# A change to a kernel

A Trainium2 kernel in Tile for eight cores. Each change is traced through the code before it is run; then its result is given, and at the end why.

## The inputs

From the reference program:

~~~python
kernel_name = 'mk_prb_d1_jaxref_r8_f9694c'
~~~

The reference program's inputs, by name, type and shape, before any split over the cores:

~~~text
L0_attn_inp: bfloat16 [1, 1024, 256]
L0_attn_rms_w: bfloat16 [256]
L0_attn_w_qkv: bfloat16 [256, 6144]
L0_attn_k_pos: bfloat16 [32, 64, 64]
L0_attn_v_pos: bfloat16 [32, 64, 64]
L0_attn_kc_w: bfloat16 [32, 64, 64, 64]
L0_attn_kc_b: bfloat16 [32, 64]
L0_attn_vc_w: bfloat16 [32, 64, 64, 64]
L0_attn_vc_b: bfloat16 [32, 64]
L0_attn_mem_kv: bfloat16 [2, 32, 4, 64]
L0_attn_w_comb: bfloat16 [256, 96]
L0_attn_b_comb: bfloat16 [96]
L0_attn_w_out: bfloat16 [2048, 256]
L0_ffn_w1: bfloat16 [1024, 256]
L0_ffn_b1: bfloat16 [1024]
L0_ffn_w2: bfloat16 [256, 1024]
L0_ffn_b2: bfloat16 [256]
~~~

## The kernel

This version passes the check below.

~~~python
from concourse import mybir
import concourse.bass as bass
BF = mybir.dt.bfloat16
F32 = mybir.dt.float32
ACT = mybir.ActivationFunctionType
ALU = mybir.AluOpType
AX = mybir.AxisListType
ET = mybir.EngineType
NB = 8
NEG = -1.0e30
SCALE = 64 ** (-0.5)
LN_EPS = 1e-5
RMS_EPS = 1.1920929e-07
def input_shard_spec():
    a = ("core_a", "core_b", "hbm")
    return {
        "L0_attn_inp": (None, a, None),
        "L0_attn_k_pos": (a, None, None),
        "L0_attn_v_pos": (a, None, None),
        "L0_attn_kc_w": (a, None, None, None),
        "L0_attn_kc_b": (a, None),
        "L0_attn_vc_w": (a, None, None, None),
        "L0_attn_vc_b": (a, None),
        "L0_attn_w_comb": (None, a),
        "L0_attn_b_comb": (a,),
        "L0_attn_w_out": (a, None),
        "L0_ffn_w1": (a, None),
        "L0_ffn_b1": (a,),
        "L0_ffn_w2": (None, a),
    }
def kernel(tc, ins, outs):
    nc = tc.nc
    ins = {k: v[(slice(None),) * len(v.shape)] for k, v in ins.items()}
    out = outs[0][0]
    groups = [list(range(8))]
    with tc.sbuf_pool(name="const", bufs=1) as cp, \
         tc.sbuf_pool(name="work", bufs=3) as wp, \
         tc.psum_pool(name="ps_s", bufs=3) as ps_s, \
         tc.psum_pool(name="ps_t", bufs=2) as ps_t, \
         tc.psum_pool(name="ps_m", bufs=3) as ps_m, \
         tc.manual_schedule(engines={ET.PE, ET.Activation, ET.DVE, ET.Pool, ET.SP}):
        def T(shape, dt, name):
            return cp.tile(shape, dt, name=name)
        def bank(tag, dt=F32, name="bank"):
            pool = {"s": ps_s, "t": ps_t, "m": ps_m}[tag]
            return pool.tile([128, 512] if dt == F32 else [128, 1024], dt, name=name, tag="b" + tag)
        def misc(dt=F32, name="misc"):
            return bank("m", dt, name)
        xt = T([128, 256], BF, "xt")
        nc.sync.dma_start(out=xt[:], in_=ins["L0_attn_inp"][0])
        wconv = T([128, 2, 2, 64, 64], BF, "wconv")
        def conv_load(kv, hh, r, j, pieces):
            n = 64 // pieces
            nm = ("L0_attn_kc_w", "L0_attn_vc_w")[kv]
            nc.sync.dma_start(out=wconv[64 * r:64 * r + 64, kv, hh, n * j:n * j + n],
                              in_=ins[nm][2 * hh + r, n * j:n * j + n].rearrange("o i t -> i o t"))
        conv_load(0, 0, 0, 0, 4)
        conv_load(0, 0, 0, 1, 4)
        rmsw = T([128, 256], BF, "rmsw")
        nc.scalar.dma_start(out=rmsw[:], in_=ins["L0_attn_rms_w"].partition_broadcast(128))
        w1 = T([128, 256], BF, "w1")
        w2 = T([128, 2, 128], BF, "w2")
        nc.gpsimd.dma_start(out=w1[:], in_=ins["L0_ffn_w1"])
        nc.gpsimd.dma_start(out=w2[:], in_=ins["L0_ffn_w2"].rearrange("(c p) f -> p c f", p=128))
        ident = T([128, 128], BF, "ident")
        nc.gpsimd.memset(ident[:], 1.0)
        nc.gpsimd.affine_select(out=ident[:], in_=ident[:], pattern=[[1, 128]], compare_op=ALU.is_equal,
                                fill=0.0, base=0, channel_multiplier=-1)
        pid = nc.sync.partition_id()
        wqk = T([128, 2, 2, 256], BF, "wqk")
        wv = T([128, 2, 268], BF, "wv")
        wsrc = ins["L0_attn_w_qkv"].rearrange("(c p) n -> p c n", p=128)
        for s in range(2):
            nc.sync.dma_start(out=wqk[:, :, s], in_=wsrc[:, :, bass.ds(pid * 256 + 2048 * s, 256)])
        nc.sync.dma_start(out=wv[:, :, 0:256], in_=wsrc[:, :, bass.ds(pid * 256 + 4096, 256)])
        pos = T([64, 2, 4, 64], BF, "pos")
        nc.sync.dma_start(out=pos[:, 0], in_=ins["L0_attn_k_pos"].rearrange("h t i -> t h i"))
        nc.sync.dma_start(out=pos[:, 1], in_=ins["L0_attn_v_pos"].rearrange("h t i -> t h i"))
        nc.gpsimd.dma_start(out=wv[:, :, 256:268], in_=ins["L0_attn_w_comb"].rearrange("(c p) n -> p c n", p=128))
        b1 = T([128, 1], BF, "b1")
        nc.gpsimd.dma_start(out=b1[:], in_=ins["L0_ffn_b1"].rearrange("(p o) -> p o", o=1))
        bcomb = T([128, 12], BF, "bcomb")
        nc.gpsimd.dma_start(out=bcomb[:], in_=ins["L0_attn_b_comb"].partition_broadcast(128))
        cb = T([128, 2, 2, 2, 64], BF, "cb")
        nc.vector.memset(cb[:], 0.0)
        cbe = T([128, 32], BF, "cbe")
        nc.vector.memset(cbe[:], 0.0)
        nc.vector.memset(cbe[:, 0:16], 1.0)
        for r in range(2):
            for j in range(2 if r == 0 else 0, 4):
                conv_load(0, 0, r, j, 4)
        conv_load(0, 1, 0, 0, 1)
        conv_load(0, 1, 1, 0, 1)
        wout = T([128, 2, 256], BF, "wout")
        nc.sync.dma_start(out=wout[:], in_=ins["L0_attn_w_out"].rearrange("(c p) n -> p c n", p=128))
        conv_load(1, 0, 0, 0, 1)
        conv_load(1, 0, 1, 0, 1)
        b2 = T([128, 256], BF, "b2")
        nc.sync.dma_start(out=b2[:], in_=ins["L0_ffn_b2"].partition_broadcast(128))
        conv_load(1, 1, 0, 0, 1)
        conv_load(1, 1, 1, 0, 1)
        wz = T([128, 512], BF, "wz")
        nc.vector.memset(wz[:], 0.0)
        def warm(n, cols=512):
            wm = bank("s", F32, "wm")
            for _ in range(n):
                nc.tensor.matmul(wm[:, 0:cols], wz[:, 0:128], wz[:, 0:cols], start=True, stop=True,
                                 skip_group_check=True)
        warm(8)
        paya = T([128, 2, 128], BF, "paya")
        payb = T([128, 130], F32, "payb")
        asum = payb[:, 128:130]
        st = T([128, 6], F32, "st")
        mv = T([128, 2], F32, "mv")
        rr = T([128, 2], F32, "rr")
        xw = T([128, 256], F32, "xw")
        xr = T([128, 256], BF, "xr")
        xn = T([128, 256], BF, "xn")
        nc.vector.bn_stats(out=st[:], in_=xt[:])
        nc.vector.bn_aggr(out=mv[:], in_=st[:])
        nc.vector.tensor_scalar(out=rr[:, 0:1], in0=mv[:, 1:2], scalar1=1.0 + RMS_EPS,
                                scalar2=RMS_EPS * LN_EPS, op0=ALU.mult, op1=ALU.add)
        nc.vector.tensor_scalar(out=rr[:, 1:2], in0=mv[:, 1:2], scalar1=LN_EPS, scalar2=None, op0=ALU.add)
        nc.vector.reciprocal(out=rr[:], in_=rr[:])
        nc.scalar.activation(out=rr[:], in_=rr[:], func=ACT.Sqrt)
        nc.vector.scalar_tensor_tensor(out=xw[:], in0=xt[:], scalar=mv[:, 0:1], in1=rmsw[:],
                                       op0=ALU.subtract, op1=ALU.mult)
        nc.vector.tensor_scalar(out=xr[:], in0=xw[:], scalar1=rr[:, 0:1], scalar2=None, op0=ALU.mult)
        tpx = misc(BF, "tpx")
        for c in range(2):
            nc.tensor.transpose(tpx[:, 128 * c:128 * c + 128], xr[:, 128 * c:128 * c + 128], ident[:])
        nc.scalar.copy(out=paya[:].rearrange("p c t -> p (c t)"), in_=tpx[:, 0:256])
        nc.vector.tensor_scalar(out=xn[:], in0=xt[:], scalar1=mv[:, 0:1], scalar2=rr[:, 1:2],
                                op0=ALU.subtract, op1=ALU.mult)
        nc.vector.tensor_reduce(out=asum[:, 0:1], in_=w1[:], axis=AX.X, op=ALU.add, apply_absolute_value=True)
        nc.vector.tensor_reduce(out=asum[:, 1:2], in_=w2[:].rearrange("p c f -> p (c f)"), axis=AX.X, op=ALU.add,
                                apply_absolute_value=True)
        tpn = misc(BF, "tpn")
        for c in range(2):
            nc.tensor.transpose(tpn[:, 128 * c:128 * c + 128], xn[:, 128 * c:128 * c + 128], ident[:])
        nc.scalar.copy(out=payb[:, 0:128].bitcast(BF), in_=tpn[:, 0:256])
        alla = T([128, 8, 2, 128], BF, "alla")
        allb = T([128, 8, 130], F32, "allb")
        warm(6)
        gpre = T([128, 1], F32, "gpre")
        nc.scalar.activation(out=gpre[:], in_=wz[:, 0:1], func=ACT.Gelu)
        with tc.collective(replica_groups=groups, shared_outs=[alla[:], allb[:]], sems=2) as cc:
            ra, rb = cc.sems
            cc.remote_dma_broadcast_einops(alla[:].rearrange("p r c t -> p r (c t)"),
                                           paya[:].rearrange("p c t -> p (c t)"), remote_sem=ra,
                                           repeat="R p f -> S p R f")
            cc.remote_dma_broadcast_einops(allb[:], payb[:], remote_sem=rb, repeat="R p f -> S p R f")
            cc.wait_inc(ra, 16, acquire=[alla[:]])
            cc.wait_inc(rb, 16, acquire=[allb[:]])
        for kv, nm in ((0, "L0_attn_kc_b"), (1, "L0_attn_vc_b")):
            for r in range(2):
                nc.gpsimd.dma_start(out=cb[64 * r:64 * r + 1, kv, :, 0, :],
                                    in_=ins[nm].rearrange("(h r) o -> r h o", r=2)[r:r + 1])
        cmask = T([128, NB, 4, 16], BF, "cmask")
        nc.gpsimd.memset(cmask[:], 0.0)
        for r in range(2):
            nc.gpsimd.affine_select(out=cmask[64 * r:64 * r + 64], in_=cmask[64 * r:64 * r + 64],
                                    pattern=[[-2, NB], [0, 4], [1, 16]], compare_op=ALU.is_ge,
                                    fill=NEG, base=-r, channel_multiplier=0)
        ng = [T([128, 128], BF, f"ng{i}") for i in range(3)]
        for t in ng:
            nc.vector.memset(t[:], 0.0)
        erow = T([128, 2, 128], BF, "erow")
        nc.vector.memset(erow[:], 0.0)
        for p in range(4):
            nc.vector.memset(erow[32 * p:32 * p + 1, p % 2], -1.0)
        onesf = T([128, 128], F32, "onesf")
        nc.vector.memset(onesf[:], 1.0)
        vaug = T([128, NB, 2, 130], BF, "vaug")
        nc.vector.memset(vaug[:, :, :, 0:130:129], 1.0)
        ckbd = T([128, 2, 2, 2, 16], BF, "ckbd")
        nc.vector.memset(ckbd[:], 0.0)
        cvbd = T([128, 2, 2, 16], BF, "cvbd")
        nc.vector.memset(cvbd[:], 0.0)
        cvW = T([128, 2, 256], BF, "cvW")
        nc.vector.memset(cvW[:], 0.0)
        smask = T([128, 2, 128], BF, "smask")
        nc.gpsimd.memset(smask[:], 0.0)
        nc.gpsimd.affine_select(out=smask[:, 0], in_=smask[:, 0], pattern=[[1, 128]],
                                compare_op=ALU.is_ge, fill=NEG, base=0, channel_multiplier=-1)
        nc.gpsimd.affine_select(out=smask[:, 1], in_=smask[:, 1], pattern=[[-1, 128]],
                                compare_op=ALU.is_ge, fill=NEG, base=0, channel_multiplier=1)
        scr = T([128, 2, 128], BF, "scr")
        selz = T([128, 2, 4, 16], BF, "selz")
        nc.gpsimd.memset(selz[:], 1.0)
        nc.gpsimd.affine_select(out=selz[:], in_=selz[:], pattern=[[-16, 2], [-32, 4], [-1, 16]],
                                compare_op=ALU.is_equal, fill=0.0, base=0, channel_multiplier=1)
        posT = T([128, 2, 2, 64], BF, "posT")
        qT = T([128, 2, 1024], BF, "qT")
        kT = T([128, 2, 1024], BF, "kT")
        kvp = T([128, 2, 2, 64, 16], BF, "kvp")
        gz = T([128, NB, 12], F32, "gz")
        def proj(s_, hh, tags):
            dst = (qT, kT)[s_]
            res = []
            for g in range(2):
                ps = bank(tags[g], F32, "pj")
                for c in range(2):
                    nc.tensor.matmul(ps[:], wqk[:, c, s_, 128 * hh:128 * hh + 128], alla[:, 4 * g:4 * g + 4, c, :],
                                     start=(c == 0), stop=(c == 1))
                nc.scalar.copy(out=dst[:, hh, 512 * g:512 * g + 512], in_=ps[:])
                res.append(ps)
            return res
        def put_kvp(kv, hh, g, n, ps):
            nc.vector.tensor_tensor(out=kvp[:, kv, hh, :, 8 * g:8 * g + n], in0=ps.rearrange("p (n t) -> p t n", t=64),
                                    in1=posT[:, kv, hh].unsqueeze(2).broadcast_to([128, 64, n]), op=ALU.add)
        def kvp_v(hh):
            tv_ = misc(BF, "tv")
            for b in range(NB):
                nc.tensor.transpose(tv_[:, 128 * b:128 * b + 128], vaug[:, b, hh, 1:129], ident[:])
            put_kvp(1, hh, 0, 16, tv_[:])
        def vnat(bp):
            pv = misc(F32, "pvb")
            for i in range(2):
                for c in range(2):
                    nc.tensor.matmul(pv[:, 256 * i:256 * i + 256], alla[:, 2 * bp + i, c, :], wv[:, c, 0:256],
                                     start=(c == 0), stop=(c == 1))
            nc.scalar.copy(out=vaug[:, 2 * bp:2 * bp + 2, :, 1:129].rearrange("p b h d -> p (b h) d"),
                           in_=pv[:].rearrange("p (a d) -> p a d", d=128))
        def gz_mm():
            pg = misc(F32, "pg")
            for b in range(NB):
                for c in range(2):
                    nc.tensor.matmul(pg[:, 12 * b:12 * b + 12], alla[:, b, c, :], wv[:, c, 256:268],
                                     start=(c == 0), stop=(c == 1))
            nc.vector.tensor_tensor(out=gz[:], in0=pg[:, 0:96].rearrange("p (b g) -> p b g", b=NB),
                                    in1=bcomb[:].unsqueeze(1).broadcast_to([128, NB, 12]), op=ALU.add)
        as2 = T([128, 2], F32, "as2")
        thr = T([128, 2, 2], F32, "thr")
        w1T = T([128, 2, 128], BF, "w1T")
        w2T = T([128, 2, 128], BF, "w2T")
        gT = T([128, 1024], BF, "gT")
        def thr_mm():
            nc.vector.tensor_reduce(out=as2[:], in_=allb[:, :, 128:130].rearrange("p r s -> p s r"), axis=AX.X,
                                    op=ALU.add)
            pthr = misc(F32, "pthr")
            nc.tensor.matmul(pthr[:, 0:2], onesf[:], as2[:], start=True, stop=True)
            nc.vector.tensor_scalar(out=thr[:, 0], in0=pthr[:, 0:2], scalar1=1.0 / 262144, scalar2=1e-8,
                                    op0=ALU.mult, op1=ALU.max)
            nc.vector.tensor_scalar(out=thr[:, 1], in0=thr[:, 0], scalar1=-0.5, scalar2=None, op0=ALU.mult)
            nc.vector.tensor_scalar(out=thr[:, 0], in0=thr[:, 0], scalar1=0.5, scalar2=None, op0=ALU.mult)
            los, wts = [], []
            ww = (w1[:], w2[:].rearrange("p c f -> p (c f)"))
            for i in range(2):
                lo = wp.tile([128, 256], BF, name="lo")
                nc.vector.tensor_scalar(out=lo[:], in0=ww[i], scalar1=thr[:, 1, i:i + 1], scalar2=None, op0=ALU.is_lt)
                los.append(lo)
            for i in range(2):
                wt = wp.tile([128, 256], BF, name="wt")
                nc.vector.scalar_tensor_tensor(out=wt[:], in0=ww[i], scalar=thr[:, 0, i:i + 1], in1=los[i][:],
                                               op0=ALU.is_gt, op1=ALU.subtract)
                wts.append(wt)
            return wts
        def ternary_t(wts):
            tpw = misc(BF, "tpw")
            for i in range(2):
                for c in range(2):
                    nc.tensor.transpose(tpw[:, 256 * i + 128 * c:256 * i + 128 * c + 128],
                                        wts[i][:, 128 * c:128 * c + 128], ident[:])
            nc.vector.tensor_copy(out=w1T[:].rearrange("p c f -> p (c f)"), in_=tpw[:, 0:256])
            nc.vector.tensor_copy(out=w2T[:].rearrange("p c f -> p (c f)"), in_=tpw[:, 256:512])
        def ffn_h(g):
            ph = bank("t", F32, "ph")
            for c in range(2):
                nc.tensor.matmul(ph[:], w1T[:, c], allb[:, 4 * g:4 * g + 4, 64 * c:64 * c + 64].bitcast(BF),
                                 start=(c == 0), stop=(c == 1))
            nc.scalar.activation(out=gT[:, 512 * g:512 * g + 512], in_=ph[:], func=ACT.Gelu, bias=b1[:])
        gth = T([128, NB, 12], F32, "gth")
        gl = T([128, NB * 4], F32, "gl")
        gv = gth[:].rearrange("p b (h g) -> p (b h) g", g=3)
        def gates():
            nc.scalar.activation(out=gth[:], in_=gz[:], func=ACT.Tanh, scale=0.5)
            nc.vector.tensor_scalar(out=gth[:], in0=gth[:], scalar1=0.5, scalar2=0.5, op0=ALU.mult, op1=ALU.add)
            nc.vector.tensor_tensor(out=gl[:], in0=gv[:, :, 0], in1=gv[:, :, 1], op=ALU.add)
        csk = T([128, 4, 2, 64], F32, "csk")
        csv_ = T([128, 4, 2, 64], BF, "csv")
        def conv(kv, hh, tags="mm"):
            cps = [bank(t, F32, "cps") for t in tags]
            for r in range(2):
                nc.tensor.matmul(cps[r][0:32, 0:128], cbe[64 * r:64 * r + 1],
                                 cb[64 * r:64 * r + 1, kv, hh].rearrange("p t o -> p (t o)"),
                                 start=True, stop=True, tile_position=(64 * r, 0), skip_group_check=True)
            for tp_ in range(32):
                c = tp_ % 4
                for r in range(2):
                    nc.tensor.matmul(
                        cps[r][32 * c:32 * c + 32, 0:128],
                        kvp[64 * r:64 * r + 64, kv, hh, 2 * tp_:2 * tp_ + 2].rearrange("p t n -> p (t n)"),
                        wconv[64 * r:64 * r + 64, kv, hh].rearrange("p o t -> p t o")[:, 2 * tp_:2 * tp_ + 2],
                        start=(0 < tp_ < 4), stop=(tp_ >= 28), tile_position=(64 * r, 32 * c), skip_group_check=True)
            dst = (csk, csv_)[kv]
            for r in range(2):
                nc.scalar.copy(out=dst[:, 2 * hh + r].rearrange("p t o -> p (t o)"), in_=cps[r][:, 0:128])
        def pick(src, s, name):
            ps = misc(F32, name)
            for hh in range(2):
                for r in range(2):
                    for t in range(2):
                        nc.tensor.matmul(ps[64 * r:64 * r + 64, 16 * hh:16 * hh + 16], src[:, 2 * hh + r, t],
                                         s[:, t], start=(t == 0), stop=(t == 1), tile_position=(0, 64 * r))
            return ps
        csf = T([128, 32, 16], F32, "csf")
        cneg = T([128, 32], F32, "cneg")
        csum = T([128, 32], F32, "csum")
        pc = T([128, 32, 16], BF, "pc")
        pcT = T([128, 4, 128], BF, "pcT")
        cstate = {}
        def comp0():
            ckp = pick(csk, self_, "ckp")
            for r in range(2):
                src = ckp[64 * r:64 * r + 64, 0:32].rearrange("p (h n) -> p h n", h=2)
                nc.vector.tensor_copy(out=ckbd[64 * r:64 * r + 64, 0, :, r, :], in_=src)
                nc.vector.tensor_tensor(out=ckbd[64 * r:64 * r + 64, 1, :, r, :], in0=src,
                                        in1=ckbd[64 * r:64 * r + 64, 0, :, r, :], op=ALU.subtract)
        def comp1():
            cs = misc(F32, "cs")
            nc.tensor.matmul(cs[:], ident[:], cmask[:].rearrange("p b h n -> p (b h n)"), start=True, stop=True,
                             skip_group_check=True)
            for b in range(NB):
                for hh in range(2):
                    o0 = 64 * b + 32 * hh
                    for e in range(2):
                        nc.tensor.matmul(cs[:, o0:o0 + 32], qT[:, hh, 128 * b:128 * b + 128],
                                         ckbd[:, e, hh].rearrange("p r n -> p (r n)"), start=False,
                                         stop=True, skip_group_check=True)
            v = cs[:].rearrange("p (a n) -> p a n", n=16)
            nc.vector.tensor_reduce(out=cneg[:], in_=v, axis=AX.X, op=ALU.max, negate=True)
            nc.vector.tensor_tensor(out=csf[:], in0=v, in1=cneg[:].unsqueeze(2).broadcast_to([128, 32, 16]),
                                    op=ALU.add)
            nc.scalar.activation(out=csf[:], in_=csf[:], func=ACT.Exp, scale=SCALE)
        def comp2():
            nc.vector.tensor_reduce(out=csum[:], in_=csf[:], axis=AX.X, op=ALU.add)
            nc.vector.reciprocal(out=csum[:], in_=csum[:])
            nc.vector.tensor_tensor(out=csum[:], in0=csum[:], in1=gv[:, :, 2], op=ALU.mult)
            nc.gpsimd.tensor_tensor(out=pc[:], in0=csf[:], in1=csum[:].unsqueeze(2).broadcast_to([128, 32, 16]),
                                    op=ALU.mult)
        def comp3():
            pct = misc(BF, "pct")
            for j in range(4):
                nc.tensor.transpose(pct[:, 128 * j:128 * j + 128],
                                    pc[:, 8 * j:8 * j + 8].rearrange("p a n -> p (a n)"), ident[:])
            nc.scalar.copy(out=pcT[:].rearrange("p j q -> p (j q)"), in_=pct[:, 0:512])
        def compv():
            cvp = pick(csv_, sel, "cvp")
            for r in range(2):
                nc.vector.tensor_copy(out=cvbd[64 * r:64 * r + 64, :, r, :],
                                      in_=cvp[64 * r:64 * r + 64, 0:32].rearrange("p (h n) -> p h n", h=2))
            cw = misc(F32, "cw")
            for par in range(2):
                for hh in range(2):
                    p0 = 64 * par + 32 * hh
                    nc.tensor.matmul(cw[p0:p0 + 32, 0:256], cvbd[:, hh].rearrange("p r n -> p (r n)"), wout[:, hh],
                                     start=True, stop=True, tile_position=(0, p0), skip_group_check=True)
            nc.vector.tensor_copy(out=cvW[0:64, 0], in_=cw[0:64, 0:256])
            nc.scalar.copy(out=cvW[64:128, 1], in_=cw[64:128, 0:256])
        S, ST, OS = {}, {}, {}
        oT = T([128, NB, 2, 128], BF, "oT")
        def step_s(b):
            k0 = 1 if b == 0 else 0
            sv = [bank("s", F32, "s_ps")[:].rearrange("p (h k c) -> p h k c", h=2, k=2) for _ in range(2)]
            for hh in range(2):
                for r in range(2):
                    nc.tensor.matmul(sv[r][:, hh, k0:2].rearrange("p k c -> p (k c)"),
                                     qT[64 * r:64 * r + 64, hh, 128 * b:128 * b + 128],
                                     kT[64 * r:64 * r + 64, hh, 128 * (b - 1 + k0):128 * (b + 1)],
                                     start=True, stop=True, tile_position=(64 * r, 0), skip_group_check=True)
            for hh in range(2):
                for r in range(2):
                    nc.vector.tensor_tensor_reduce(out=scr[:, k0:2], in0=sv[r][:, hh, k0:2], in1=smask[:, k0:2],
                                                   scale=1.0, scalar=-3.0e38, op0=ALU.add, op1=ALU.max,
                                                   accum_out=ng[b % 3][:, 64 * r + 32 * hh:64 * r + 32 * hh + 1])
        def step_n(b):
            tn = misc(BF, "tn")
            nc.tensor.transpose(tn[:, 0:128], ng[b % 3][:], ident[:])
            nT = wp.tile([128, 128], BF, name="nT")
            nc.scalar.copy(out=nT[:], in_=tn[:, 0:128])
            S[b] = nT
        def step_t(b):
            k0 = 1 if b == 0 else 0
            nT = S.pop(b)
            pT = wp.tile([128, 2, 2, 2, 128], BF, name="pT")
            tv = []
            for r in range(2):
                t_ps = bank("t", F32, "t_ps")
                tv.append(t_ps[:].rearrange("p (k h c) -> p k h c", k=2, h=2))
            for hh in range(2):
                for r in range(2):
                    nc.tensor.matmul(tv[r][:, k0:2, hh], erow[64 * r:64 * r + 64, hh],
                                     nT[64 * r:64 * r + 64].unsqueeze(1).broadcast_to([64, 2 - k0, 128]),
                                     start=(hh == 0), stop=True, tile_position=(64 * r, 0), skip_group_check=True)
            for k in range(k0, 2):
                for hh in range(2):
                    for r in range(2):
                        kb = b - 1 + k
                        nc.tensor.matmul(tv[r][:, k, hh], kT[64 * r:64 * r + 64, hh, 128 * kb:128 * kb + 128],
                                         qT[64 * r:64 * r + 64, hh, 128 * b:128 * b + 128],
                                         start=False, stop=True, tile_position=(64 * r, 0),
                                         skip_group_check=True)
            for r in range(2):
                nc.scalar.activation(out=pT[:, r, k0:2], in_=tv[r][:, k0:2], func=ACT.Exp, scale=SCALE)
                for k in range(k0, 2):
                    sg = 1 if k == 1 else -1
                    nc.gpsimd.affine_select(out=pT[:, r, k], in_=pT[:, r, k], pattern=[[0, 2], [sg, 128]],
                                            compare_op=ALU.is_ge, fill=0.0, base=0, channel_multiplier=-sg)
            ST[b] = pT
        def step_pv(b):
            k0 = 1 if b == 0 else 0
            pT = ST.pop(b)
            o_ps = misc(F32, "o_ps")
            for h in (0, 2, 1, 3):
                hh, r = h // 2, h % 2
                for k in range(k0, 2):
                    nc.tensor.matmul(o_ps[:, 65 * h:65 * h + 65], pT[:, r, k, hh], vaug[:, b - 1 + k, hh, 65 * r:65 * r + 65],
                                     start=(k == k0), stop=(k == 1))
            ov = o_ps[:, 0:260].rearrange("p (h d) -> p h d", h=2)
            sc = wp.tile([128, 2, 2], F32, name="sc")
            nc.vector.reciprocal(out=sc[:], in_=ov[:, :, 0:130:129])
            nc.vector.tensor_tensor(out=sc[:], in0=sc[:], in1=gl[:, 4 * b:4 * b + 4].rearrange("p (h r) -> p h r", h=2),
                                    op=ALU.mult)
            osb = wp.tile([128, 2, 128], BF, name="osb")
            for hh in range(2):
                for r in range(2):
                    nc.scalar.mul(out=osb[:, hh, 64 * r:64 * r + 64], in_=ov[:, hh, 64 * r + 1:64 * r + 65],
                                  mul=sc[:, hh, r:r + 1])
            OS[b] = osb
        def step_o(b):
            osb = OS.pop(b)
            ot = misc(BF, "ot")
            for hh in range(2):
                nc.tensor.transpose(ot[:, 128 * hh:128 * hh + 128],
                                    osb[:, hh], ident[:])
            nc.scalar.copy(out=oT[:, b].rearrange("p h q -> p (h q)"), in_=ot[:, 0:256])
        proj(0, 0, "ss")
        wts = thr_mm()
        k0_ps = proj(1, 0, "mm")
        proj(0, 1, "st")
        tpp = misc(BF, "tpp")
        for kv in range(2):
            for hh in range(2):
                o0 = 128 * kv + 64 * hh
                nc.tensor.transpose(tpp[:, o0:o0 + 64], pos[:, kv, 2 * hh:2 * hh + 2].rearrange("t r i -> t (r i)"),
                                    ident[0:64, 0:64])
        nc.vector.tensor_copy(out=posT[:].rearrange("p a b t -> p (a b t)"), in_=tpp[:, 0:256])
        ternary_t(wts)
        put_kvp(0, 0, 0, 8, k0_ps[0][:])
        put_kvp(0, 0, 1, 8, k0_ps[1][:])
        k1_ps = proj(1, 1, "mm")
        for g in range(2):
            ffn_h(g)
        epre = T([128, 1], F32, "epre")
        nc.scalar.activation(out=epre[:], in_=gT[:, 1023:1024], func=ACT.Exp, scale=0.0)
        step_s(0)
        gz_mm()
        put_kvp(0, 1, 0, 8, k1_ps[0][:])
        put_kvp(0, 1, 1, 8, k1_ps[1][:])
        step_n(0)
        vnat(0)
        gates()
        step_s(1)
        sel = T([128, 2, 16], BF, "sel")
        self_ = T([128, 2, 16], F32, "self")
        nc.vector.tensor_reduce(out=self_[:], in_=selz[:].rearrange("p t c n -> p t n c"), axis=AX.X, op=ALU.add)
        nc.vector.tensor_copy(out=sel[:], in_=self_[:])
        w2Tf = w2T[:].rearrange("p c d -> p (c d)")
        wps = {}
        def w_part(ch, g, tag):
            w = bank(tag, F32, "w_ps")
            wps[ch, g] = w
            v = w[:].rearrange("p (b f) -> p b f", b=4)
            cs_ = slice(128 * ch, 128 * ch + 128)
            for i in range(4):
                b = 4 * g + i
                nc.tensor.matmul(v[:, i], gT[:, 128 * b:128 * b + 128], w2Tf[:, cs_], start=(i == 0), stop=True,
                                 skip_group_check=True)
                for hh in range(2):
                    nc.tensor.matmul(v[:, i], oT[:, b, hh], wout[:, hh, cs_], start=False, stop=True,
                                     skip_group_check=True)
        xb = T([128, 256], F32, "xb")
        extra = {
            0: lambda: vnat(1),
            1: lambda: (vnat(2), conv(0, 0)),
            2: lambda: vnat(3),
            3: lambda: (conv(0, 1), comp0(), kvp_v(0)),
            4: lambda: comp1(),
            5: lambda: (comp2(), kvp_v(1), conv(1, 0)),
            6: lambda: (comp3(), w_part(0, 0, "s")),
            7: lambda: (w_part(1, 0, "s"), conv(1, 1), compv()),
        }
        for b in range(NB + 2):
            if b < NB:
                step_t(b)
            if 0 <= b - 1 < NB:
                step_pv(b - 1)
            if b + 1 < NB:
                step_n(b + 1)
            if 0 <= b - 2 < NB:
                step_o(b - 2)
            if b + 2 < NB:
                step_s(b + 2)
            if b in extra:
                extra[b]()
        w_part(0, 1, "s")
        w_part(1, 1, "t")
        nc.gpsimd.tensor_tensor(out=xb[:], in0=xt[:], in1=b2[:], op=ALU.add)
        part = T([128, 2, NB, 128], BF, "part")
        rcv = T([128, 2, 8, 128], BF, "rcv")
        for ch in range(2):
            cs_ = slice(128 * ch, 128 * ch + 128)
            for g in range(2):
                v = wps[ch, g][:].rearrange("p (b f) -> p b f", b=4)
                for i in range(4):
                    b = 4 * g + i
                    nc.tensor.matmul(v[:, i], pcT[:, b // 2], cvW[:, b % 2, cs_], start=False, stop=True,
                                     skip_group_check=True)
                (nc.scalar.copy, nc.vector.tensor_copy)[g](
                    out=part[:, ch, 4 * g:4 * g + 4].rearrange("p b f -> p (b f)"), in_=wps[ch, g][:])
        full = T([128, 8, 2, 128], BF, "full")
        fin = T([128, 2, 128], BF, "fin")
        with tc.collective(replica_groups=groups, shared_outs=[rcv[:, 0], rcv[:, 1]], sems=2) as c0:
            for ch in range(2):
                c0.remote_dma_broadcast_einops(rcv[:, ch], part[:, ch], remote_sem=c0.sems[ch],
                                               rearrange="R p S f -> S p R f")
            for ch in range(2):
                c0.wait_inc(c0.sems[ch], 16, acquire=[rcv[:, ch]])
        for ch in range(2):
            f_ps = misc(F32, "f_ps")
            for s in range(8):
                nc.tensor.matmul(f_ps[:, 0:128], ident[:], rcv[:, ch, s], start=(s == 0), stop=(s == 7))
            nc.vector.tensor_tensor(out=fin[:, ch], in0=f_ps[:, 0:128], in1=xb[:, 128 * ch:128 * ch + 128], op=ALU.add)
        with tc.collective(replica_groups=groups, shared_outs=[full[:, :, 0], full[:, :, 1]], sems=2) as c2:
            for ch in range(2):
                c2.remote_dma_broadcast_einops(full[:, :, ch], fin[:, ch], remote_sem=c2.sems[ch],
                                               repeat="R p f -> S p R f")
            for ch in range(2):
                c2.wait_inc(c2.sems[ch], 16, acquire=[full[:, :, ch]])
        nc.sync.dma_start(out=out.rearrange("(r p) d -> p r d", p=128), in_=full[:].rearrange("p r c f -> p r (c f)"))
~~~

## The check

Each version is built for the chip and then run in the instruction-level simulator with its race detector on. The run must end, and the outputs must be finite and agree with the reference within bounds. A version can fail by a data race, a semaphore race, a deadlock, NaN or inf, wrong values, a read of memory that it has not written, or a refusal by the build. The simulator fills memory that was never written with NaN and refuses most reads of bytes that still belong to an earlier tile. Tile gives a tile its slot at its first write; tiles of one tag take their slots in the order in which the code first writes them, while other ready work may be reordered; a deadlock over slots is found when the kernel is built. The race detector takes semaphore waits and drains, with what follows from them, as order. Queue order serves between TensorE's matmuls and transposes, except in the row-tile case below; on another engine it does not order a compute instruction's write after an earlier compute instruction's read, whatever the distance. It also counts as data races, when nothing orders them, two engines on one PSUM bank and 32-partition quadrant, reads included; two matmuls from different row tiles of one tiling mode into one bank and quadrant; and two Pool instructions in which different Q7 cores both read or both write the same 16 partitions, the cores being counted from each operand's start partition. A wait on an engine's compute instruction covers its earlier compute instructions. Most reads of SBUF or PSUM bytes last written under another tensor's name are refused, padding included.

## Change 1, to the kernel above

~~~diff
--- before.py
+++ after.py
@@ -35,9 +35,9 @@
     groups = [list(range(8))]
     with tc.sbuf_pool(name="const", bufs=1) as cp, \
          tc.sbuf_pool(name="work", bufs=3) as wp, \
-         tc.psum_pool(name="ps_s", bufs=3) as ps_s, \
+         tc.psum_pool(name="ps_s", bufs=2) as ps_s, \
          tc.psum_pool(name="ps_t", bufs=2) as ps_t, \
-         tc.psum_pool(name="ps_m", bufs=3) as ps_m, \
+         tc.psum_pool(name="ps_m", bufs=4) as ps_m, \
          tc.manual_schedule(engines={ET.PE, ET.Activation, ET.DVE, ET.Pool, ET.SP}):
         def T(shape, dt, name):
             return cp.tile(shape, dt, name=name)
@@ -185,7 +185,7 @@
                                 compare_op=ALU.is_ge, fill=NEG, base=0, channel_multiplier=-1)
         nc.gpsimd.affine_select(out=smask[:, 1], in_=smask[:, 1], pattern=[[-1, 128]],
                                 compare_op=ALU.is_ge, fill=NEG, base=0, channel_multiplier=1)
-        scr = T([128, 2, 128], BF, "scr")
+        scr = [T([128, 2, 128], BF, f"scr{i}") for i in range(4)]
         selz = T([128, 2, 4, 16], BF, "selz")
         nc.gpsimd.memset(selz[:], 1.0)
         nc.gpsimd.affine_select(out=selz[:], in_=selz[:], pattern=[[-16, 2], [-32, 4], [-1, 16]],
@@ -238,7 +238,7 @@
         def thr_mm():
             nc.vector.tensor_reduce(out=as2[:], in_=allb[:, :, 128:130].rearrange("p r s -> p s r"), axis=AX.X,
                                     op=ALU.add)
-            pthr = misc(F32, "pthr")
+            pthr = bank("s", F32, "pthr")
             nc.tensor.matmul(pthr[:, 0:2], onesf[:], as2[:], start=True, stop=True)
             nc.vector.tensor_scalar(out=thr[:, 0], in0=pthr[:, 0:2], scalar1=1.0 / 262144, scalar2=1e-8,
                                     op0=ALU.mult, op1=ALU.max)
@@ -257,7 +257,7 @@
                 wts.append(wt)
             return wts
         def ternary_t(wts):
-            tpw = misc(BF, "tpw")
+            tpw = bank("s", BF, "tpw")
             for i in range(2):
                 for c in range(2):
                     nc.tensor.transpose(tpw[:, 256 * i + 128 * c:256 * i + 128 * c + 128],
@@ -371,7 +371,7 @@
                                      start=True, stop=True, tile_position=(64 * r, 0), skip_group_check=True)
             for hh in range(2):
                 for r in range(2):
-                    nc.vector.tensor_tensor_reduce(out=scr[:, k0:2], in0=sv[r][:, hh, k0:2], in1=smask[:, k0:2],
+                    nc.vector.tensor_tensor_reduce(out=scr[2 * hh + r][:, k0:2], in0=sv[r][:, hh, k0:2], in1=smask[:, k0:2],
                                                    scale=1.0, scalar=-3.0e38, op0=ALU.add, op1=ALU.max,
                                                    accum_out=ng[b % 3][:, 64 * r + 32 * hh:64 * r + 32 * hh + 1])
         def step_n(b):
@@ -423,10 +423,9 @@
             nc.vector.tensor_tensor(out=sc[:], in0=sc[:], in1=gl[:, 4 * b:4 * b + 4].rearrange("p (h r) -> p h r", h=2),
                                     op=ALU.mult)
             osb = wp.tile([128, 2, 128], BF, name="osb")
-            for hh in range(2):
-                for r in range(2):
-                    nc.scalar.mul(out=osb[:, hh, 64 * r:64 * r + 64], in_=ov[:, hh, 64 * r + 1:64 * r + 65],
-                                  mul=sc[:, hh, r:r + 1])
+            nc.vector.tensor_tensor(out=osb[:].rearrange("p h (r d) -> p h r d", r=2),
+                                    in0=ov[:, :, 1:129].rearrange("p h (r d) -> p h r d", r=2),
+                                    in1=sc[:].unsqueeze(3).broadcast_to([128, 2, 2, 64]), op=ALU.mult)
             OS[b] = osb
         def step_o(b):
             osb = OS.pop(b)
@@ -438,18 +437,18 @@
         proj(0, 0, "ss")
         wts = thr_mm()
         k0_ps = proj(1, 0, "mm")
-        proj(0, 1, "st")
-        tpp = misc(BF, "tpp")
+        proj(0, 1, "tt")
+        tpp = bank("s", BF, "tpp")
         for kv in range(2):
             for hh in range(2):
                 o0 = 128 * kv + 64 * hh
                 nc.tensor.transpose(tpp[:, o0:o0 + 64], pos[:, kv, 2 * hh:2 * hh + 2].rearrange("t r i -> t (r i)"),
                                     ident[0:64, 0:64])
         nc.vector.tensor_copy(out=posT[:].rearrange("p a b t -> p (a b t)"), in_=tpp[:, 0:256])
+        k1_ps = proj(1, 1, "mm")
         ternary_t(wts)
         put_kvp(0, 0, 0, 8, k0_ps[0][:])
         put_kvp(0, 0, 1, 8, k0_ps[1][:])
-        k1_ps = proj(1, 1, "mm")
         for g in range(2):
             ffn_h(g)
         epre = T([128, 1], F32, "epre")
@@ -458,8 +457,8 @@
         gz_mm()
         put_kvp(0, 1, 0, 8, k1_ps[0][:])
         put_kvp(0, 1, 1, 8, k1_ps[1][:])
+        vnat(0)
         step_n(0)
-        vnat(0)
         gates()
         step_s(1)
         sel = T([128, 2, 16], BF, "sel")
@@ -492,19 +491,19 @@
             7: lambda: (w_part(1, 0, "s"), conv(1, 1), compv()),
         }
         for b in range(NB + 2):
+            if b + 1 < NB:
+                step_n(b + 1)
             if b < NB:
                 step_t(b)
             if 0 <= b - 1 < NB:
                 step_pv(b - 1)
-            if b + 1 < NB:
-                step_n(b + 1)
             if 0 <= b - 2 < NB:
                 step_o(b - 2)
             if b + 2 < NB:
                 step_s(b + 2)
             if b in extra:
                 extra[b]()
-        w_part(0, 1, "s")
+        w_part(0, 1, "t")
         w_part(1, 1, "t")
         nc.gpsimd.tensor_tensor(out=xb[:], in0=xt[:], in1=b2[:], op=ALU.add)
         part = T([128, 2, NB, 128], BF, "part")
~~~

### Trace

1. The diff, hunk by hunk.
- Pools: `ps_s` goes from 3 to 2 slots and `ps_m` from 3 to 4; `ps_t` stays at 2.
- `scr` becomes four tiles, `scr0` to `scr3`, each [128,2,128] BF.
- `pthr` and `tpw` move from tag m to tag s.
- `step_s` writes `scr[2 * hh + r]`.
- `step_pv` replaces four ScalarE `mul`s by one VectorE `tensor_tensor` into `osb`.
- Prologue: `proj(0, 1, "tt")`, `tpp` in s, `proj(1, 1, "mm")` before `ternary_t`, `vnat(0)` before `step_n(0)`.
- Loop: `step_n(b + 1)` moves ahead of `step_t(b)`.
- `w_part(0, 1, ...)` moves from s to t.

2. PSUM total. Each tile is 512 F32 or 1024 BF, so 2048 bytes, one bank. Slots are 2+2+4 = 8, and the Trainium skill's PSUM page gives 8 banks of 2 KiB per partition. The sum is exact, with no padding left over. SBUF grows by 3 × 512 bytes; the largest tile, `wconv`, is 32 KiB and most others are at most 8 KiB, so space is not close.

3. Tag s through the prologue. Order of first writes: wm, wm, proj(0,0) g0, g1, pthr, tpp, tpw, sv(0) two, sv(1) two. Call the slots A and B. The wm tiles take A and B; proj g0 takes A, g1 takes B; pthr takes A once ACT has copied g0 out; tpp takes B after ACT's copy of g1; tpw takes A after DVE has read pthr. Then sv(0) takes B and A after `posT` is copied and `w1T`, `w2T` are written. Does any release wait on work queued behind the waiter? DVE runs: thr work, the `posT` copy, the two ternary copies, `put_kvp`. PE runs: pthr, proj(1,0), proj(0,1), tpp, proj(1,1), tpw. Each DVE step needs only PE work already issued, so there is no cycle.

4. Tag m through the prologue. Order: tpx, tpn, k0a, k0b, k1a, k1b, pg, pvb, tn. With four slots, k0a and k0b can share the pool with tpx and tpn, and k1a, k1b take the slots that ACT's two payload copies freed. Now k0a, k0b, k1a and k1b are all live when `ternary_t` runs; would tpw stall? It is in s, so it does not. pg then needs k0a, released by `put_kvp(0, 0, 0, 8, k0_ps[0][:])`, which on DVE follows the ternary copies. pvb needs k0b, likewise. tn can take pg's slot, released by the `gz` add; ahead of that on DVE stand step_s(0)'s reductions, whose PE work, like pg's, precedes tn. This closes without a cycle.

5. Tag t. `proj(0, 1, "tt")` takes both slots; ACT copies both; `ffn_h(0)` and `ffn_h(1)` reuse them and are drained by Gelu; step_t(0) takes both next. `w1T` is written in `ternary_t`, before `ffn_h` in the code.

6. Is `posT` ready before its readers? `tpp` still precedes `put_kvp(0, 0, ...)`, and `tpp` has the same BF shape, [128,1024], so columns 0:256 cover all four transposes. The s bank holding `tpp` was last read by ACT, and its release orders the K=64 transposes after the full-row matmuls.

7. Row tiles in s. sv[0] and sv[1] come from row groups 0 and 64. With two slots, do they share a bank? No: both are live together, so they hold A and B. If step_s(b+1) gives a bank to the other row tile, a DVE reduction has read the old tile between, and the release puts the new write behind that read. The wm tiles have no reader, but proj after them uses all 128 rows as well, so TensorE queue order serves.

8. Loop order. At b=0: step_n(1) reads `ng[1]`, written by the pre-loop step_s(1); step_t(0) pops `S[0]`, set by the pre-loop step_n(0). At b=4: step_n(5) reads `ng[2]`, written by step_s(5) at b=3; later step_s(6) writes `ng[0]`, last read by step_n(3) at b=2. At b=6: step_n(7) reads `ng[1]`, from step_s(7) at b=5. At b=7 no step_n runs and step_t(7) pops `S[7]`. Two `nT` tiles live at most, against three slots.

9. Could the earlier step_n deadlock? Its `ng` comes from DVE work issued in the previous iteration, ahead of step_pv(b-1)'s DVE work. Its m slot is freed by earlier-issued work: at b=4, for example, the preceding m tiles are conv's cps pair, ckp and tv, drained by ACT and DVE ops that do not depend on tn(5). No cycle.

10. Tail of s and t. The last step_s is step_s(7) at b=5. `w_part(0, 0, "s")` at b=6 and `w_part(1, 0, "s")` at b=7 take both s slots and hold them to the end; is s asked for again? The old third request, `w_part(0, 1, "s")`, would have found no slot, but it is now `"t"`. t's last earlier tenants are step_t(7)'s two, drained by Exp at b=7. So `w_part(0, 1, "t")` and `w_part(1, 1, "t")` get both slots, and nothing later asks for t. `f_ps` is in m.

11. Accumulation in the moved w_part. `start=(i == 0)` clears the bits of the whole bank; i=1..3 begin with clear bits and overwrite, then the `oT` and `pcT` matmuls add. Four blocks of 128 columns fill one bank, and no other group opens in it.

12. The new VectorE multiply. Column layout per `hh` in `ov`: 0 ones, 1..64 v for r=0, 65..128 v for r=1, 129 ones. `ov[:, :, 1:129]` split as (r d) gives r=0 at 1..64 and r=1 at 65..128, the same columns as `64 * r + 1:64 * r + 65`. `sc[:].unsqueeze(3)` is [128,2,2,1] broadcast to 64, so scale [hh,r] meets its own head. Output `osb` covers 2×2×64 = 256 elements, all of them.

13. Legality and order of that multiply. One input in PSUM, one in SBUF, within the limit of one PSUM tensor input that the skill's PSUM page gives. Output is bf16 into SBUF, so the 4-byte PSUM write rule is not involved. Shapes have three free dims, matching the three 3-D patterns named for tensor_tensor. `sc` is written by the preceding VectorE op; Tile tracks that read-after-write and places the wait. `osb` is read by the PE transpose in step_o, also tracked. ACT no longer touches `o_ps`, which removes one engine from that bank.

14. `scr` tiles: b=0 writes only `[:, 1:2]`, and nothing reads `scr`, so no unwritten bytes are read. The reductions still write disjoint columns 0, 32, 64, 96 of `ng`.

15. Weighing. No fault was met in slots, ordering, shapes or values. The riskiest new access is the two-slot s pool with w_part held to the end; `w_part(0, 1, "t")` closes it. Next is the four-dimensional broadcast multiply, closed by the column count of step 12. The forecast is that the version will pass.

Verdict before the run: it passes the check (chance of passing: 88 in 100).

### Result

The version passed the check.

## Why change 1 passed

A near version deadlocked:

~~~text
concourse.bass_interp.DeadlockException: Deadlock detected!
Tile w_ps_1227 (needed by I-1228, InstMatmult from kernel.py::477) is waiting for a slot of tag 'bs' of pool 'ps_s' (bufs=2); all of that tag's slots are held by w_ps_1052, w_ps_1104.
If the tiles on a line above must be live at the same time, raise bufs= for their tag or give some of them another tag.
Core 0, ins I-1229, InstMatmult from kernel.py::480 deadlocked waiting for instruction I-1228, InstMatmult from kernel.py::477 to start in instruction I-1229
Core 0, ins I-1230, InstMatmult from kernel.py::480 deadlocked waiting for instruction I-1229, InstMatmult from kernel.py::480 to start in instruction I-1230
[cut]
~~~

From that version to this one:

~~~diff
--- before.py
+++ after.py
@@ -504,5 +504,5 @@
             if b in extra:
                 extra[b]()
-        w_part(0, 1, "s")
+        w_part(0, 1, "t")
         w_part(1, 1, "t")
         nc.gpsimd.tensor_tensor(out=xb[:], in0=xt[:], in1=b2[:], op=ALU.add)
~~~

The easiest place to break is the s pool, cut from three slots to two. `w_part(0, 0, "s")` in `extra[6]` and `w_part(1, 0, "s")` in `extra[7]` take both slots and keep them. Their last readers, the copies into `part`, follow the `pcT` matmuls in the final `ch` loop, and those matmuls stand behind all four `w_part` calls on TensorE.

A third s tile therefore could not get a slot. `w_part(0, 1, "t")` avoids asking for one. The t pool has two slots, last used by `step_t(7)` and freed by its Exp activations, so `w_part(0, 1, "t")` and `w_part(1, 1, "t")` each get one. Four accumulators then hold two s banks and two t banks.

The near version kept `w_part(0, 1, "s")`. Its message has w_ps_1227 waiting for tag 'bs' of 'ps_s' (bufs=2), with w_ps_1052 and w_ps_1104 holding the slots; only `w_part` makes tiles named `w_ps`, and its only s calls before the waiting one are in `extra[6]` and `extra[7]`, so the holders are those two accumulators. I-1229 and I-1230 then queue behind I-1228. The rule, stated by the message, is that tiles live together need that many slots of their tag. In the kernel before the change, `bufs=3` gave s room for the third.

On a chip. No chip run of this version is shown, and a pass in the simulator leaves that open.

The trace in hindsight. Step 10 decided it: it counts the two s slots held to the end by `w_part(0, 0, "s")` and `w_part(1, 0, "s")`, and finds `w_part(0, 1, "t")` taking a slot freed after `step_t(7)`. The near version's message confirms that count. The recounts hold: 2+2+4 = 8 banks, four m tiles (two cps, ckp, tv) before tn of block 5, and `osb` at 256 elements. The pass settles, for this check, the slot order of steps 3, 4 and 9, and the shape and operands of the new VectorE multiply in steps 12 and 13. No step rested on left-out lines.

To carry over. When a change cuts a PSUM tag's `bufs`, count the tiles of that tag whose last readers come only after a later request for the tag on the same queue, and check that the remaining slots, or another tag's, cover them.
